# A change to a kernel

A Trainium2 kernel in Tile for eight cores. Each change is traced through the code before it is run; then its result is given, and at the end why.

## The inputs

From the reference program:

~~~python
kernel_name = 'mk_metaformer_d1_conv_nchw512_r4_dc0041'
~~~

The reference program's inputs, by name, type and shape, before any split over the cores:

~~~text
x: bfloat16 [16, 128, 28, 28]
L0_conv_dw_w: bfloat16 [128, 1, 3, 3]
L0_conv_dw_b: bfloat16 [128]
L0_conv_bn1_g: bfloat16 [128]
L0_conv_bn1_b: bfloat16 [128]
L0_conv_bn1_m: bfloat16 [128]
L0_conv_bn1_v: bfloat16 [128]
L0_conv_pw_w: bfloat16 [128, 128, 1, 1]
L0_conv_pw_b: bfloat16 [128]
L0_conv_bn2_g: bfloat16 [128]
L0_conv_bn2_b: bfloat16 [128]
L0_conv_bn2_m: bfloat16 [128]
L0_conv_bn2_v: bfloat16 [128]
L0_ffn_Wr: bfloat16 [128, 8]
L0_ffn_W1: bfloat16 [8, 128, 512]
L0_ffn_b1: bfloat16 [8, 512]
L0_ffn_W2: bfloat16 [8, 512, 128]
L0_ffn_b2: bfloat16 [8, 128]
~~~

## The kernel

This version passes the check below.

~~~python
import numpy as np
import ml_dtypes
from concourse import bass, mybir
from concourse.libnrt import get_dma_mask_from_physical, logical_to_physical_core_id, CoreAddress
F32 = mybir.dt.float32
BF = mybir.dt.bfloat16
U32 = mybir.dt.uint32
ACT = mybir.ActivationFunctionType
OP = mybir.AluOpType
AX = mybir.AxisListType
NCH = 16
CT = 98
KS = 24
NE = 8
D = 128
TOK = NCH * CT
CAP = 1024
ITERS = 3
KP = 32
PAY = 26
GROUPS = [list(range(8))]
def input_shard_spec():
    return {"x": (("core_a", "core_b", "hbm"), None, None, None)}
def _const_table():
    p = np.arange(128)
    cols = {}
    cols["ident"] = np.eye(128)
    cols["mean"] = np.full((128, 128), 1.0 / 128)
    cols["g8"] = (p[:, None] % 8 == p[None, :] % 8)
    chunk = 4 * (p // 8 % 4) + p // 32
    cols["s16"] = (chunk[:, None] == np.arange(16)[None, :])
    cols["me"] = (p[:, None] % 8 == np.arange(8)[None, :])
    cols["mc4"] = (chunk[:, None] % 4 == np.arange(4)[None, :])
    sel = np.zeros((128, 4, 8))
    sel[p, chunk // 4, p % 8] = 1
    cols["selge"] = sel.reshape(128, 32)
    cols["cent"] = np.eye(128) - 1.0 / 128
    cols["mc16"] = (p[:, None] // 8 == np.arange(16)[None, :])
    cols["io98"] = np.tile(np.arange(98.0)[None, :], (128, 1))
    off, at = {}, 0
    for k, v in cols.items():
        off[k] = (at, at + v.shape[1])
        at += v.shape[1]
    arr = np.concatenate([np.asarray(v, np.float32) for v in cols.values()], 1)
    return arr.astype(ml_dtypes.bfloat16), off
def _const32():
    p = np.arange(128)
    cols = {}
    cols["iop"] = p[:, None].astype(np.float32)
    st = np.zeros((128, ITERS, 3), np.float32)
    for k in range(ITERS):
        for i in range(3):
            st[:, k, i] = (i + 1) * 4.0 ** -(k + 1)
    cols["step"] = st.reshape(128, -1)
    cols["ident"] = np.eye(128)
    cols["g8"] = (p[:, None] % 8 == p[None, :] % 8)
    cols["g8m"] = (p[:, None] % 8 == p[None, :] % 8) / 128.0
    cols["mc16"] = (p[:, None] // 8 == np.arange(16)[None, :])
    cols["io16"] = np.tile(np.arange(16.0)[None, :], (128, 1))
    off, at = {}, 0
    for k, v in cols.items():
        off[k] = (at, at + v.shape[1])
        at += v.shape[1]
    return np.concatenate([np.asarray(v, np.float32) for v in cols.values()], 1), off
def kernel(tc, ins, outs):
    nc = tc.nc
    E = mybir.EngineType
    with tc.sbuf_pool(name="cst", bufs=1) as cst, tc.sbuf_pool(name="wk", bufs=1) as wk, \
            tc.sbuf_pool(name="rot", bufs=4) as rot, tc.psum_pool(name="ps", bufs=2) as ps:
        with tc.manual_schedule(engines={E.PE, E.DVE, E.Activation, E.Pool}):
            _body(tc, nc, ins, outs[0], cst, wk, rot, ps)
def _body(tc, nc, ins, out, cst, wk, rot, ps):
    PE, DV, AC, PO = nc.tensor, nc.vector, nc.scalar, nc.gpsimd
    x_d = ins["x"]
    cb_np, cbo = _const_table()
    cf_np, cfo = _const32()
    cb_d = nc.inline_tensor(cb_np, name="cb_table")
    cf_d = nc.inline_tensor(cf_np, name="cf_table")
    def bo():
        return ps.tile([128, 512], F32, name="o", bufs=3)
    def bh():
        return ps.tile([128, 512], F32, name="h", bufs=3)
    def by():
        return ps.tile([128, 512], F32, name="y", bufs=2)
    x_sb = wk.tile([128, 2, 784], BF, name="x_sb")
    cb = cst.tile([128, cb_np.shape[1]], BF, name="cb")
    cf = cst.tile([128, cf_np.shape[1]], F32, name="cf")
    dw = cst.tile([128, 9], BF, name="dw")
    prow = cst.tile([10, 128], BF, name="prow")
    pw = cst.tile([128, 128], BF, name="pw")
    wr = cst.tile([128, 8], BF, name="wr")
    b2r = cst.tile([128, 128], BF, name="b2r")
    w1 = cst.tile([128, NE, 512], BF, name="w1")
    w1l = cst.tile([128, NE, 512], BF, name="w1l")
    w1p = cst.tile([128, NE, 512], BF, name="w1p")
    w2 = cst.tile([128, NE, 4, 128], BF, name="w2")
    names = ["bn1_v", "bn2_v", "bn1_g", "bn2_g", "dw_b", "bn1_m", "bn1_b", "pw_b", "bn2_m", "bn2_b"]
    def row(eng, n):
        i = names.index(n)
        eng.dma_start(out=prow[i:i + 1, :], in_=ins["L0_conv_" + n][:].unsqueeze(0))
    nc.sync.dma_start(out=x_sb[:, 0, :], in_=x_d[0].rearrange("c h w -> c (h w)"))
    AC.dma_start(out=cb[:], in_=cb_d[:])
    PO.dma_start(out=dw[:], in_=ins["L0_conv_dw_w"][:].rearrange("c o h w -> c (o h w)"))
    nc.sync.dma_start(out=x_sb[:, 1, :], in_=x_d[1].rearrange("c h w -> c (h w)"))
    row(AC, "bn1_v")
    row(AC, "bn2_v")
    AC.preload_act_table_set("natural_log_exp_and_others")
    row(PO, "bn2_g")
    row(PO, "pw_b")
    row(PO, "bn2_m")
    for n in ["bn1_g", "dw_b", "bn1_m", "bn1_b", "bn2_b"]:
        row(nc.sync, n)
    PO.dma_start(out=pw[:], in_=ins["L0_conv_pw_w"][:].rearrange("o i h w -> o (i h w)"))
    PO.dma_start(out=wr[:], in_=ins["L0_ffn_Wr"][:])
    nc.sync.dma_start(out=cf[:], in_=cf_d[:])
    nc.sync.dma_start(out=w1[:], in_=ins["L0_ffn_W1"][:].rearrange("e d f -> d e f"))
    nc.sync.dma_start(out=w1l[0:127, :, :],
                      in_=ins["L0_ffn_W1"][:, 127, :].unsqueeze(0).to_broadcast([127, NE, 512]))
    nc.sync.dma_start(out=w1p[127:128, :, :], in_=ins["L0_ffn_b1"][:].unsqueeze(0))
    nc.sync.dma_start(out=w2[:], in_=ins["L0_ffn_W2"][:].rearrange("e (p t) d -> p e t d", t=4))
    PO.dma_start(out=b2r[:], in_=ins["L0_ffn_b2"][:].unsqueeze(0).to_broadcast([16, 8, 128]))
    def CB(k):
        return cb[:, cbo[k][0]:cbo[k][1]]
    def CF(k):
        return cf[:, cfo[k][0]:cfo[k][1]]
    wsrc = cst.tile([128, 512], BF, name="wsrc")
    DV.memset(wsrc[:], 0.0)
    eps = cst.tile([128, 4], F32, name="eps")
    DV.memset(eps[:, 0:1], 1e-6)
    DV.memset(eps[:, 1:2], 1e-5)
    DV.memset(eps[:, 2:3], float(np.float32(np.e)))
    wcf = cst.tile([128, 8], F32, name="wcf")
    wcb = cst.tile([128, 16], BF, name="wcb")
    xpad = wk.tile([128, 2, 30, 30], BF, name="xpad")
    DV.memset(xpad[:], 0.0)
    hT = [wk.tile([128, 4, 8, KP], BF, name="hT%d" % i) for i in range(3)]
    for t in hT:
        DV.memset(t[:], 0.0)
    xT = wk.tile([CT, NCH, D], BF, name="xT")
    PO.memset(xT[:, :, 127:128], 1.0)
    idxf = wk.tile([128, KP], BF, name="idxf")
    wVp = wk.tile([128, KP], BF, name="wVp")
    PO.memset(idxf[:], -1.0)
    PO.memset(wVp[:], 0.0)
    pay = wk.tile([128, PAY], F32, name="pay")
    PO.memset(pay[:, 24:26], 0.0)
    sel = cst.tile([128, NCH, CT], BF, name="sel")
    PO.tensor_copy(sel[:], CB("s16").unsqueeze(2).to_broadcast([128, NCH, CT]))
    b2c = cst.tile([128, NCH, D], BF, name="b2c")
    def w1sub(e):
        PO.tensor_tensor(w1p[0:127, e, :], w1[0:127, e, :], w1l[0:127, e, :], OP.subtract)
    prm = cst.tile([128, 10], F32, name="prm")
    P_ = {n: prm[:, i:i + 1] for i, n in enumerate(names)}
    sc = cst.tile([128, 8], F32, name="sc")
    bias1, bias2 = sc[:, 0:1], sc[:, 1:2]
    inv = sc[:, 6:8]
    inv1, inv2 = sc[:, 6:7], sc[:, 7:8]
    diag = cst.tile([128, 9, 128], BF, name="diag")
    pws = cst.tile([128, 128], BF, name="pws")
    pwt = cst.tile([128, 128], BF, name="pwt")
    h1 = wk.tile([128, 2, 784], BF, name="h1")
    am = wk.tile([128, 8], F32, name="am")
    pwm = wk.tile([128, 2, 128], BF, name="pwm")
    h2 = wk.tile([128, 2, 784], F32, name="h2")
    xcs, sqs, vps, rss, cps, pps = {}, {}, {}, {}, {}, {}
    def hs(i):
        return slice(392 * i, 392 * i + 392)
    warm = bh()
    for _ in range(7):
        PE.matmul(warm[:, 0:512], lhsT=wsrc[:, 0:128], rhs=wsrc[:], start=True, stop=True)
    def cen(i):
        xcs[i] = bo() if i < 3 else by()
        PE.matmul(xcs[i][:, 0:392], lhsT=CB("cent"), rhs=x_sb[:, i // 2, hs(i % 2)], start=True, stop=True)
    def sq(i):
        sqs[i] = rot.tile([128, 392], BF, name="sq")
        AC.activation(sqs[i][:], xcs[i][:, 0:392], ACT.Square)
    def var(i):
        vps[i] = bh()
        PE.matmul(vps[i][:, 0:392], lhsT=CB("mean"), rhs=sqs[i][:], start=True, stop=True)
    def ln(i):
        rss[i] = rot.tile([128, 392], F32, name="rs")
        AC.activation(rss[i][:], vps[i][:, 0:392], ACT.Ln, bias=eps[:, 0:1])
    def ex(i):
        AC.activation(rss[i][:], rss[i][:], ACT.Exp, scale=-0.5)
    def xhat(i):
        b, hh = divmod(i, 2)
        DV.scalar_tensor_tensor(xpad[:, b, 1 + 14 * hh:15 + 14 * hh, 1:29],
                                xcs[i][:, 0:392].rearrange("p (h w) -> p h w", w=28), inv1,
                                rss[i][:].rearrange("p (h w) -> p h w", w=28), OP.mult, OP.mult)
    def conv(i, t0=0, t1=9):
        b, hh = divmod(i, 2)
        if t0 == 0:
            cps[i] = bo()
        for t in range(t0, t1):
            dy, dx = divmod(t, 3)
            PE.matmul(cps[i][:, 0:392].rearrange("p (h w) -> p h w", w=28), lhsT=diag[:, t, :],
                      rhs=xpad[:, b, 14 * hh + dy:14 * hh + dy + 14, dx:dx + 28], start=t == 0, stop=t == 8)
    def h1e(i):
        b, hh = divmod(i, 2)
        AC.activation(h1[:, b, hs(hh)], cps[i][:, 0:392], ACT.Relu, bias=bias1)
    def max1(i):
        b, hh = divmod(i, 2)
        jk = rot.tile([128, 392], BF, name="jk1")
        DV.tensor_scalar(jk[:], h1[:, b, hs(hh)], 1.0, am[:, i - 1:i] if hh else 0.0, OP.mult, OP.max,
                         accum_out=am[:, i:i + 1])
    def mask1(b):
        DV.scalar_tensor_tensor(pwm[:, b, :], am[:, 2 * b + 1:2 * b + 2].to_broadcast([128, 128]), 4.0, pwt[:],
                                OP.is_ge, OP.mult)
    def pwc(b):
        for hh in range(2):
            i = 2 * b + hh
            pps[i] = bh()
            PE.matmul(pps[i][:, 0:392], lhsT=pwm[:, b, :], rhs=h1[:, b, hs(hh)], start=True, stop=True)
    def h2e(i):
        AC.activation(h2[:, i // 2, hs(i % 2)], pps[i][:, 0:392], ACT.Relu, bias=bias2)
    def max2(i):
        b, hh = divmod(i, 2)
        jk = rot.tile([128, 392], BF, name="jk1")
        DV.tensor_scalar(jk[:], h2[:, b, hs(hh)], 1.0, am[:, 3 + i:4 + i] if hh else 0.0, OP.mult, OP.max,
                         accum_out=am[:, 4 + i:5 + i])
    cm = wk.tile([128, 2, 128], BF, name="cm")
    wcm = wk.tile([128, 2, 16], BF, name="wcm")
    dm = wk.tile([128, 2, 128], BF, name="dm")
    def mk_(dst, src, b):
        DV.scalar_tensor_tensor(dst, am[:, 5 + 2 * b:6 + 2 * b].to_broadcast(list(dst.shape)), 0.001, src,
                                OP.is_ge, OP.mult)
    def maskw(b):
        mk_(cm[:, b, :], CB("cent"), b)
        mk_(wcm[:, b, :], wcb[:], b)
    mkc = wk.tile([128, 2], F32, name="mkc")
    def maskd(b):
        DV.tensor_scalar(mkc[:, b:b + 1], am[:, 5 + 2 * b:6 + 2 * b], 0.001, None, OP.is_ge)
        mk_(dm[:, b, :], CB("ident"), b)
    t32 = wk.tile([128, 4, 2, CT], F32, name="t32")
    def resid(q):
        b, hh = divmod(q, 2)
        sl = slice(392 * hh, 392 * hh + 196)
        DV.scalar_tensor_tensor(t32[:, q, :, :].rearrange("p c j -> p (c j)"), h2[:, b, sl], mkc[:, b:b + 1],
                                x_sb[:, b, sl], OP.mult, OP.add)
    def dummy(tile, n, w=512):
        for _ in range(n):
            PE.matmul(tile[:, 0:w], lhsT=wsrc[:, 0:128], rhs=wsrc[:, 0:w], start=True, stop=True)
    h2h = wk.tile([128, TOK], BF, name="h2h")
    h2l = wk.tile([128, TOK], BF, name="h2l")
    ssq = wk.tile([CT, NCH], F32, name="ssq")
    rstd = wk.tile([CT, NCH], F32, name="rstd")
    LT = wk.tile([CT, NCH, 8], F32, name="LT")
    LP = wk.tile([CT, 4, 4, 8], F32, name="LP")
    xf = x_sb[:].rearrange("p b s -> p (b s)")
    cts = {}
    tk = {}
    def hi_(eng, i):
        if eng is AC:
            AC.activation(h2h[:, hs(i)], pps[i][:, 0:392], ACT.Relu, bias=bias2)
        else:
            eng.tensor_copy(h2h[:, hs(i)], h2[:, i // 2, hs(i % 2)])
    def lo_(eng, i):
        eng.tensor_tensor(h2l[:, hs(i)], h2[:, i // 2, hs(i % 2)], h2h[:, hs(i)], OP.subtract)
    def tok_mm(q, part):
        if part == 0:
            cts[q] = bo() if q < 3 else bh()
        src = (xf, h2h, h2l)[part]
        cen_, wca = (CB("cent"), wcb) if part == 0 else (cm[:, q // 2, :], wcm[:, q // 2, :])
        for k in range(4):
            c = 4 * q + k
            sl = slice(CT * c, CT * c + CT)
            n = 8 if part == 2 else 16
            lo8 = tk["ps"][0:CT, 16 * c:16 * c + n]
            PE.matmul(cts[q][0:CT, 128 * k:128 * k + 128], lhsT=src[:, sl], rhs=cen_,
                      start=part == 0 and k == 0, stop=part == 2 and k == 3)
            if part == 0 and q < 2 or part == 1 and q >= 2:
                PE.matmul(lo8, lhsT=xf[:, sl], rhs=wcb[:], start=c % 8 == 0, stop=False)
            if part:
                PE.matmul(lo8, lhsT=src[:, sl], rhs=wca[:, 0:n], start=False, stop=part == 2 and c % 8 == 7)
    s2 = {}
    def sqa(q, acc):
        s2[q] = rot.tile([CT, 512], F32, name="s2")
        if acc:
            for k in range(4):
                AC.activation(s2[q][:, 128 * k:128 * k + 128], cts[q][0:CT, 128 * k:128 * k + 128], ACT.Square,
                              accum_out=ssq[:, 4 * q + k:4 * q + k + 1])
        else:
            AC.activation(s2[q][:], cts[q][0:CT, :], ACT.Square)
    def red(q):
        DV.tensor_reduce(ssq[:, 4 * q:4 * q + 4], s2[q][:].rearrange("p (k d) -> p k d", d=D), AX.X, OP.add)
    def rst(b):
        bs = slice(8 * b, 8 * b + 8)
        AC.activation(rstd[:, bs], ssq[:, bs], ACT.Ln, bias=eps[0:CT, 1:2], scale=1.0 / D)
        AC.activation(rstd[:, bs], rstd[:, bs], ACT.Exp, scale=-0.5)
    def ltn(b):
        bs = slice(8 * b, 8 * b + 8)
        tv = tk["ps"][0:CT, 128 * b:128 * b + 128].rearrange("p (c h e) -> p c h e", h=2, e=8)
        DV.tensor_reduce(LT[:, bs, :], tv.rearrange("p c h e -> p c e h"), AX.X, OP.add)
    def ltm(b):
        bs = slice(8 * b, 8 * b + 8)
        DV.tensor_tensor(LP[:, :, 2 * b:2 * b + 2, :].rearrange("p r q e -> p q r e"),
                         LT[:, bs, :].rearrange("p (q r) e -> p q r e", r=4),
                         rstd[:, bs].rearrange("p (q r) -> p q r", r=4).unsqueeze(3).to_broadcast([CT, 2, 4, 8]),
                         OP.mult)
    def xte(q, ks=range(4)):
        for k in ks:
            c = 4 * q + k
            AC.activation(xT[:, c, 0:127], cts[q][0:CT, 128 * k:128 * k + 127], ACT.Copy, scale=rstd[:, c:c + 1])
    def xted(q):
        for k in range(4):
            c = 4 * q + k
            DV.tensor_scalar(xT[:, c, 0:127], cts[q][0:CT, 128 * k:128 * k + 127], rstd[:, c:c + 1], None, OP.mult)
    for t in range(9):
        DV.tensor_scalar(diag[:, t, :], CB("ident"), dw[:, t:t + 1], None, OP.mult)
    cen(0)
    cen(1)
    cen(2)
    cen(3)
    sq(0)
    sq(1)
    var(0)
    var(1)
    c0 = bh()
    pp = by()
    PE.matmul(pp[:, 0:10], lhsT=prow[:], rhs=CB("ident")[0:10, 0:10], start=True, stop=True)
    PE.matmul(pp[:, 16:24], lhsT=CB("mean"), rhs=wr[:], start=True, stop=True)
    DV.tensor_copy(prm[:], pp[:, 0:10])
    tl = rot.tile([128, 2], F32, name="tl")
    ln(0)
    ln(1)
    AC.activation(tl[:], prm[:, 0:2], ACT.Ln, bias=eps[:, 1:2])
    ex(0)
    AC.activation(tl[:], tl[:], ACT.Exp, scale=-0.5)
    ex(1)
    sq(2)
    sq(3)
    DV.tensor_mul(inv, tl[:], prm[:, 2:4])
    DV.tensor_scalar(pws[:], pw[:], inv2, None, OP.mult)
    xhat(0)
    DV.tensor_sub(sc[:, 4:5], P_["dw_b"], P_["bn1_m"])
    DV.tensor_sub(sc[:, 5:6], P_["pw_b"], P_["bn2_m"])
    xhat(1)
    dummy(c0, 9)
    PE.matmul(pp[:, 128:256], lhsT=pws[:], rhs=CB("ident"), start=True, stop=True)
    cps[0] = bo()
    for t in range(3):
        PE.matmul(cps[0][:, 0:392].rearrange("p (h w) -> p h w", w=28), lhsT=diag[:, t, :],
                  rhs=xpad[:, 0, 0:14, t:t + 28], start=t == 0, stop=False)
    var(2)
    var(3)
    conv(0, 3)
    DV.scalar_tensor_tensor(bias1, sc[:, 4:5], inv1, P_["bn1_b"], OP.mult, OP.add)
    DV.scalar_tensor_tensor(bias2, sc[:, 5:6], inv2, P_["bn2_b"], OP.mult, OP.add)
    DV.tensor_copy(pwt[:], pp[:, 128:256])
    DV.tensor_sub(wcf[:], wr[:], pp[:, 16:24])
    DV.tensor_copy(wcb[:, 0:8], wcf[:])
    DV.tensor_sub(wcb[:, 8:16], wcf[:], wcb[:, 0:8])
    ln(2)
    ln(3)
    ex(2)
    ex(3)
    xhat(2)
    xhat(3)
    h1e(0)
    conv(1)
    max1(0)
    h1e(1)
    max1(1)
    mask1(0)
    conv(2)
    pwc(0)
    conv(3)
    h1e(2)
    max1(2)
    h2e(0)
    max2(0)
    h2e(1)
    max2(1)
    maskw(0)
    h1e(3)
    max1(3)
    mask1(1)
    PO.tensor_tensor(b2c[:], b2r[:].unsqueeze(1).to_broadcast([128, NCH, D]),
                     CB("s16").unsqueeze(2).to_broadcast([128, NCH, D]), OP.mult)
    w1sub(0)
    w1sub(1)
    hi_(PO, 0)
    lo_(PO, 0)
    hi_(PO, 1)
    lo_(PO, 1)
    w1sub(2)
    tk["ps"] = by()
    tok_mm(0, 0)
    tok_mm(1, 0)
    tok_mm(2, 0)
    pwc(1)
    h2e(2)
    h2e(3)
    max2(2)
    tok_mm(3, 0)
    tok_mm(0, 1)
    tok_mm(1, 1)
    tok_mm(0, 2)
    tok_mm(1, 2)
    hi_(AC, 3)
    max2(3)
    maskw(1)
    hi_(PO, 2)
    lo_(PO, 2)
    lo_(DV, 3)
    w1sub(3)
    w1sub(4)
    w1sub(5)
    w1sub(6)
    w1sub(7)
    tok_mm(2, 1)
    tok_mm(3, 1)
    tok_mm(2, 2)
    tok_mm(3, 2)
    sqa(0, True)
    sqa(1, True)
    rst(0)
    maskd(0)
    maskd(1)
    for q in range(4):
        resid(q)
    xted(0)
    ltn(0)
    ltm(0)
    ltn(1)
    sqa(2, False)
    red(2)
    sqa(3, True)
    rst(1)
    ltm(1)
    l_ps = by()
    dmy = bh()
    dummy(dmy, 6)
    PE.transpose(l_ps[:, 0:CT], LP[:].rearrange("p r q e -> p (r q e)"), CF("ident")[0:CT, 0:CT])
    dummy(dmy, 9)
    xte(1)
    L = wk.tile([128, CT], F32, name="L")
    V, S = pay[:, 0:24], pay[:, 24:25]
    idx = wk.tile([128, KS], U32, name="idx")
    nv0 = wk.tile([128, 1], F32, name="nv0")
    cur = l_ps[:, 0:CT]
    for r in range(3):
        v8 = V[:, 8 * r:8 * r + 8]
        DV.max(v8, cur)
        if r == 0:
            DV.tensor_scalar(nv0[:], V[:, 0:1], -1.0, None, OP.mult)
        if r < 2:
            nxt = rot.tile([128, CT], F32, name="lrep")
            DV.match_replace(nxt[:], v8, cur, -3.0e38)
        DV.max_index(idx[:, 8 * r:8 * r + 8], v8, cur)
        if r < 2:
            cur = nxt[:]
    eL = wk.tile([128, CT], F32, name="eL")
    eV = wk.tile([128, KS], F32, name="eV")
    AC.activation(eL[:], l_ps[:, 0:CT], ACT.Exp, bias=nv0[:], accum_out=S)
    AC.copy(L[:], l_ps[:, 0:CT])
    xte(2)
    AC.activation(eV[:], V, ACT.Exp, bias=nv0[:])
    G = wk.tile([128, 8, PAY], F32, name="G")
    with tc.collective(replica_groups=GROUPS, shared_outs=[G[:]], sems=1) as cc:
        inc = cc.remote_dma_broadcast_einops(G[:], pay[:], remote_sem=cc.sems[0], repeat="R p f -> S p R f")
        cc.wait_inc(cc.sems[0], inc, acquire=[G[:]])
    GV = G[:, :, 0:24]
    AC.preload_act_table_set("gelu_and_others")
    xte(3)
    DV.tensor_copy(idxf[:, 0:KS], idx[:])
    R = wk.tile([128, NE, KS], BF, name="R")
    DV.tensor_tensor(R[:], idxf[:, 0:KS].unsqueeze(1).to_broadcast([128, NE, KS]),
                     CB("me").unsqueeze(2).to_broadcast([128, NE, KS]), OP.mult)
    ix4 = wk.tile([128, 4, KP], BF, name="ix4")
    DV.tensor_tensor(ix4[:], idxf[:].unsqueeze(1).to_broadcast([128, 4, KP]),
                     CB("mc4").unsqueeze(2).to_broadcast([128, 4, KP]), OP.mult)
    Pm = wk.tile([CT, NCH, NE * KS], BF, name="Pm")
    X = wk.tile([128, NE, NCH, KS], BF, name="X")
    ibs, xss = {}, {}
    def cks(j):
        return [8 * (j // 4) + j % 4 + 4 * k for k in range(2)]
    def pmv(j):
        return Pm[:, 8 * (j // 4):8 * (j // 4) + 8, :].rearrange("p (k b) s -> p k b s", b=4)[:, :, j % 4, :]
    def ib_a():
        for j in range(4):
            ibs[j] = bo() if j < 3 else by()
        for k in range(2):
            for j in range(4):
                rs = slice(32 * j, 32 * j + 32)
                PE.matmul(ibs[j][0:CT, 192 * k:192 * k + 192], lhsT=sel[rs, cks(j)[k], :],
                          rhs=R[rs, :, :].rearrange("p e k -> p (e k)"), start=True, stop=True,
                          tile_position=(32 * j, 0))
    def ib(j):
        ibs[j] = bo()
        for k, c in enumerate(cks(j)):
            PE.matmul(ibs[j][0:CT, 192 * k:192 * k + 192], lhsT=sel[:, c, :],
                      rhs=R[:].rearrange("p e k -> p (e k)"), start=True, stop=True)
    def pm(j):
        DV.tensor_scalar(pmv(j), ibs[j][0:CT, 0:384].rearrange("p (k s) -> p k s", k=2),
                         CF("iop")[0:CT, :], None, OP.is_equal)
    def xs(j):
        xss[j] = bh() if j % 2 else by()
        for k, c in enumerate(cks(j)):
            PE.matmul(xss[j][:, 192 * k:192 * k + 192], lhsT=xT[:, c, :], rhs=Pm[:, c, :],
                      start=True, stop=True)
    def xe(j):
        hf, par = divmod(j, 4)
        AC.copy(X[:, :, 8 * hf:8 * hf + 8, :].rearrange("p e (k b) s -> p k b e s", b=4)[:, :, par, :, :],
                xss[j][:, 0:384].rearrange("p (k e s) -> p k e s", k=2, e=NE))
    PT = wk.tile([128, 32, CT], BF, name="PT")
    def ptb(j):
        PO.tensor_scalar(PT[:, j, :], CB("io98"), icol[:, j:j + 1], None, OP.is_equal)
    icol = wk.tile([128, 32], F32, name="icol")
    ic_ps = bh()
    ib_a()
    PE.matmul(ic_ps[:, 0:32], lhsT=ix4[:].rearrange("p c k -> p (c k)"), rhs=CB("selge"), start=True, stop=True)
    pm(0)
    DV.tensor_copy(icol[:], ic_ps[:, 0:32])
    pm(1)
    xs(0)
    xe(0)
    pm(2)
    xs(1)
    xe(1)
    pm(3)
    xs(2)
    xe(2)
    xs(3)
    xe(3)
    st = {}
    def pre_a():
        m78 = wk.tile([128, 2], F32, name="m78")
        DV.tensor_reduce(m78[:], G[:, :, 7:9].rearrange("p r k -> p k r"), AX.X, OP.add)
        st["b_ps"] = bo()
        PE.matmul(st["b_ps"][:, 0:2], lhsT=CF("g8m"), rhs=m78[:], start=True, stop=True)
    def pre_b():
        mm = wk.tile([128, 2], F32, name="mm")
        gg = wk.tile([128, 2], F32, name="gg")
        DV.tensor_copy(mm[:], st["b_ps"][:, 0:2])
        DV.tensor_scalar(gg[:, 1:2], mm[:, 0:1], mm[:, 1:2], 1.9, OP.subtract, OP.mult)
        DV.scalar_tensor_tensor(gg[:, 0:1], gg[:, 1:2], -1.3 / 1.9, mm[:, 0:1], OP.mult, OP.add)
        steps = wk.tile([128, ITERS, 3], F32, name="steps")
        DV.tensor_scalar(steps[:].rearrange("p k i -> p (k i)"), CF("step"), gg[:, 1:2], None, OP.mult)
        st.update(steps=steps, lo=gg[:, 0:1])
    def count_v(k):
        cn = rot.tile([128, 3], BF, name="cn")
        for i in range(3):
            jk = rot.tile([128, 8, KS], BF, name="jk")
            DV.scalar_tensor_tensor(jk[:], GV, st["lo"],
                                    st["steps"][:, k, i:i + 1].unsqueeze(2).to_broadcast([128, 8, KS]),
                                    OP.subtract, OP.is_ge, accum_out=cn[:, i:i + 1])
        st["cn"] = cn
    def count_p(n=3, pad=0):
        st["n_ps"] = bo()
        for _ in range(pad):
            PE.matmul(st["n_ps"][:, 128:512], lhsT=wsrc[:, 0:128], rhs=wsrc[:, 0:384], start=True, stop=True)
        PE.matmul(st["n_ps"][:, 0:n], lhsT=CB("g8"), rhs=st["cn"][:, 0:n], start=True, stop=True)
    def update(k):
        jn = rot.tile([128, 4], F32, name="jn")
        lo2 = rot.tile([128, 1], F32, name="lo2")
        DV.tensor_scalar(jn[:, 0:3], st["n_ps"][:, 0:3], CAP - 0.5, 0.0, OP.is_ge, OP.add, accum_out=jn[:, 3:4])
        DV.scalar_tensor_tensor(lo2[:], jn[:, 3:4], st["steps"][:, k, 0:1], st["lo"], OP.mult, OP.add)
        st["lo"] = lo2[:]
    def gmax_v():
        gm = wk.tile([128, 1], F32, name="gm")
        gmx = wk.tile([128, 16], BF, name="gmx")
        DV.tensor_reduce(gm[:], G[:, :, 0:1], AX.XY, OP.max)
        DV.tensor_scalar(gmx[:], CB("mc16"), gm[:], None, OP.mult)
        st["gmx"] = gmx
    def gmax_p():
        st["g_ps"] = bo()
        PE.matmul(st["g_ps"][:, 0:16], lhsT=CB("g8"), rhs=st["gmx"][:], start=True, stop=True)
    def pre_e():
        ng = wk.tile([128, 1], F32, name="ng")
        m9 = wk.tile([128, 9], F32, name="m9")
        e8 = wk.tile([128, 9], F32, name="e8")
        DV.tensor_reduce(ng[:], st["g_ps"][:, 0:16], AX.X, OP.max)
        DV.tensor_scalar(m9[:, 0:8], G[:, :, 0:1].squeeze(2), ng[:], None, OP.subtract)
        DV.tensor_scalar(m9[:, 8:9], V[:, 0:1], ng[:], None, OP.subtract)
        PO.tensor_tensor(e8[:], eps[:, 2:3].to_broadcast([128, 9]), m9[:], OP.pow)
        st.update(e8=e8)
    def z_v():
        e8 = st["e8"]
        zr = wk.tile([128, 8], F32, name="zr")
        zp = wk.tile([128, 1], F32, name="zp")
        zh = wk.tile([128, 2], BF, name="zh")
        DV.scalar_tensor_tensor(zr[:], e8[:, 0:8], 1.0, G[:, :, 24:25].squeeze(2), OP.mult, OP.mult, accum_out=zp[:])
        DV.tensor_copy(zh[:, 0:1], zp[:])
        DV.tensor_sub(zh[:, 1:2], zp[:], zh[:, 0:1])
        st["zh"] = zh
    def z_p():
        st["z_ps"] = bo()
        PE.matmul(st["z_ps"][:, 0:2], lhsT=CB("g8"), rhs=st["zh"][:], start=True, stop=True)
    eVf = wk.tile([128, KS], F32, name="eVf")
    eLf = wk.tile([128, CT], F32, name="eLf")
    def z_e():
        fz = wk.tile([128, 2], F32, name="fz")
        DV.tensor_reduce(fz[:, 0:1], st["z_ps"][:, 0:2], AX.X, OP.add)
        DV.reciprocal(fz[:, 0:1], fz[:, 0:1])
        DV.tensor_mul(fz[:, 1:2], fz[:, 0:1], st["e8"][:, 8:9])
        DV.tensor_scalar(eVf[:], eV[:], fz[:, 1:2], None, OP.mult)
        DV.tensor_scalar(eLf[:], eL[:], fz[:, 1:2], None, OP.mult)
    Dg = wk.tile([128, 8, KS], F32, name="Dg")
    DVl = wk.tile([128, KS], F32, name="DVl")
    DLl = wk.tile([128, CT], F32, name="DLl")
    s16 = wk.tile([128, 16], F32, name="s16")
    def fin_a():
        w = st["steps"][:, ITERS - 1, 0:1]
        Qv = wk.tile([128, 8, KS], F32, name="Qv")
        q8 = wk.tile([128, 8], F32, name="q8")
        qx = wk.tile([128, 16, 8], F32, name="qx")
        DV.tensor_scalar(Dg[:], GV, st["lo"], None, OP.subtract)
        DV.scalar_tensor_tensor(Qv[:], Dg[:], w, Dg[:], OP.is_lt, OP.mult)
        DV.max(q8[:], Qv[:].rearrange("p r k -> p (r k)"))
        DV.tensor_tensor(qx[:], q8[:].unsqueeze(1).to_broadcast([128, 16, 8]),
                         CF("mc16").unsqueeze(2).to_broadcast([128, 16, 8]), OP.mult)
        st["qx"] = qx
        cn = rot.tile([128, 3], BF, name="cn")
        jk = rot.tile([128, 8, KS], BF, name="jk")
        DV.tensor_scalar(jk[:], Dg[:], w, 0.0, OP.is_ge, OP.add, accum_out=cn[:, 0:1])
        st["cn"] = cn
    def fin_p():
        st["q_ps"] = bo()
        PE.matmul(st["q_ps"][:, 0:128], lhsT=CF("g8"), rhs=st["qx"][:].rearrange("p c i -> p (c i)"),
                  start=True, stop=True)
        count_p(1)
    def fin_b():
        q2 = wk.tile([128, 128], F32, name="q2")
        mi = wk.tile([128, 1], F32, name="mi")
        th = wk.tile([128, 1], F32, name="th")
        thr = wk.tile([128, 1], F32, name="thr")
        qp = st["q_ps"][:, 0:128]
        DV.max(s16[:, 0:8], qp)
        DV.tensor_scalar(DVl[:], V, st["lo"], None, OP.subtract)
        DV.match_replace(q2[:], s16[:, 0:8], qp, -3.0e38)
        DV.tensor_scalar(mi[:], st["n_ps"][:, 0:1], -1.0, CAP - 1.0, OP.mult, OP.add)
        DV.max(s16[:, 8:16], q2[:])
        DV.tensor_scalar(DLl[:], L[:], st["lo"], None, OP.subtract)
        jp = wk.tile([128, 16], F32, name="jp")
        DV.scalar_tensor_tensor(jp[:], CF("io16"), mi[:], s16[:], OP.is_equal, OP.mult, accum_out=th[:])
        DV.scalar_tensor_tensor(thr[:], st["steps"][:, ITERS - 1, 0:1], -1e-6, th[:], OP.mult, OP.add)
        st["thr"] = thr
    PTw = wk.tile([128, 32, CT], BF, name="PTw")
    wd = wk.tile([128, CT], BF, name="wd")
    wcol = wk.tile([128, 32], F32, name="wcol")
    def weights():
        thr = st["thr"]
        DV.scalar_tensor_tensor(wVp[:, 0:KS], DVl[:], thr[:], eVf[:], OP.is_ge, OP.mult)
        wv4 = wk.tile([128, 4, KP], BF, name="wv4")
        DV.tensor_tensor(wv4[:], wVp[:].unsqueeze(1).to_broadcast([128, 4, KP]),
                         CB("mc4").unsqueeze(2).to_broadcast([128, 4, KP]), OP.mult)
        st["wv4"] = wv4
        DV.scalar_tensor_tensor(wd[:], DLl[:], thr[:], eLf[:], OP.is_ge, OP.mult)
    def weights_p():
        wc_ps = bo()
        PE.matmul(wc_ps[:, 0:32], lhsT=st["wv4"][:].rearrange("p c k -> p (c k)"), rhs=CB("selge"),
                  start=True, stop=True)
        DV.tensor_copy(wcol[:], wc_ps[:, 0:32])
    def ptw(eng, g, lo=0, hi=8):
        a, b = 8 * g + lo, 8 * g + hi
        eng.tensor_tensor(PTw[:, a:b, :], PT[:, a:b, :],
                          wcol[:, a:b].unsqueeze(2).to_broadcast([128, hi - lo, CT]), OP.mult)
    Y = wk.tile([128, 4, NE, D], BF, name="Y")
    yps = {}
    def ffn1(u):
        hf, e = divmod(u, NE)
        h = hT[u % 3]
        for pr in range(2):
            hp = bh()
            for k in range(2):
                ft = 2 * pr + k
                PE.matmul(hp[:, 256 * k:256 * k + 192], lhsT=w1p[:, e, :].rearrange("d (p t) -> d p t", t=4)[:, :, ft],
                          rhs=X[:, e, 8 * hf:8 * hf + 8, :].rearrange("p c k -> p (c k)"), start=True, stop=True)
            AC.activation(h[:, 2 * pr:2 * pr + 2, :, 0:KS],
                          hp[:].rearrange("p (t s) -> p t s", t=2)[:, :, 0:192].rearrange(
                              "p t (c k) -> p t c k", k=KS), ACT.Gelu)
    def ffn2(u):
        hf, e = divmod(u, NE)
        h = hT[u % 3]
        yps[u] = by()
        for g in range(2):
            for ft in range(4):
                PE.matmul(yps[u][:, 128 * g:128 * g + 128],
                          lhsT=h[:, ft, 4 * g:4 * g + 4, :].rearrange("p c k -> p (c k)"),
                          rhs=w2[:, e, ft, :], start=ft == 0, stop=ft == 3)
    def yev(u, eng):
        hf, e = divmod(u, NE)
        o_, i_ = Y[:, 2 * hf:2 * hf + 2, e, :], yps[u][:, 0:256].rearrange("p (g d) -> p g d", d=D)
        if eng is DV:
            DV.tensor_copy(o_, i_)
        else:
            AC.copy(o_, i_)
    ob = wk.tile([128, TOK], BF, name="ob")
    cps_ = {}
    def comb_a(hf, g):
        if (hf, g) == (1, 1):
            cps_[3] = [bh(), bh(), by(), by()]
        elif g == 0:
            cps_[2 * hf] = [bo(), bo(), bo(), bh()]
            cps_[2 * hf + 1] = cps_[2 * hf]
    def comb_t(hf, g):
        for si, src in enumerate((xf, h2h)):
            for c4 in range(2, 4):
                c = 8 * hf + 4 * g + c4
                PE.matmul(cps_[2 * hf + g][c4][:, 98 * g:98 * g + 98], lhsT=dm[:, hf, :] if si else CB("ident"),
                          rhs=src[:, CT * c:CT * c + CT], start=si == 0, stop=False)
    def comb_y(hf, g):
        for c4 in range(4):
            c, rs = 8 * hf + 4 * g + c4, slice(32 * c4, 32 * c4 + 32)
            PE.matmul(cps_[2 * hf + g][c4][:, 98 * g:98 * g + 98], lhsT=b2c[rs, c, :], rhs=wd[rs, :],
                      start=c4 < 2, stop=False, tile_position=(32 * c4, 0))
        for e in range(NE):
            for c4 in range(4):
                rs = slice(32 * c4, 32 * c4 + 32)
                PE.matmul(cps_[2 * hf + g][c4][:, 98 * g:98 * g + 98], lhsT=Y[rs, 2 * hf + g, e, :],
                          rhs=PTw[rs, 8 * (2 * hf + g) + e, :], start=False,
                          stop=e == NE - 1, tile_position=(32 * c4, 0))
    def comb_o(hf, g, n=1):
        for c4 in range(4):
            c = 8 * hf + 4 * g + c4
            o_ = ob[:, 784 * hf:784 * hf + 784].rearrange("p (g c j) -> p g c j", g=2, c=4)[:, g:g + n, c4, :]
            i_ = cps_[2 * hf + g][c4][:, 98 * g:98 * g + 98 * n].rearrange("p (g j) -> p g j", j=CT)
            if c4 < 2:
                DV.tensor_tensor(o_, i_, t32[:, 2 * hf + g:2 * hf + g + n, c4, :], OP.add)
            else:
                AC.copy(o_, i_)
    def gx(j):
        xs(j)
        xe(j)
    def dpt(j):
        DV.tensor_scalar(PT[:, j, :], CB("io98"), icol[:, j:j + 1], None, OP.is_equal)
    for j in range(12):
        ptb(j)
    pre_a()
    ib(4)
    ib(5)
    pm(4)
    pre_b()
    count_v(0)
    gmax_v()
    P_, A_, B_ = {}, {}, {}
    P_[0] = [lambda: count_p(3, 3), lambda: pm(5), lambda: update(0), lambda: count_v(1)]
    A_[0] = [lambda: ib(6), lambda: ib(7), gmax_p, pre_e]
    A_[0] += [lambda j=j: ptb(j) for j in range(12, 24)]
    B_[0] = [lambda: gx(4)]
    A_[1] = [count_p, lambda: pm(6), lambda: update(1), lambda: count_v(2)]
    B_[1] = [lambda: gx(5)]
    A_[2] = [count_p, lambda: pm(7), lambda: update(2), fin_a, z_v]
    B_[2] = [lambda: gx(6)]
    B_[3] = [lambda: gx(7)]
    P_[4] = [fin_p, z_p, z_e, fin_b, weights]
    B_[5] = [weights_p, lambda: ptw(PO, 1, 4, 8), lambda: ptw(DV, 0), lambda: ptw(DV, 1, 0, 4)]
    B_[5] += [lambda j=j: ptb(j) for j in range(24, 28)]
    A_[9] = [lambda: comb_a(0, 0), lambda: comb_t(0, 0), lambda: comb_y(0, 0), lambda: comb_t(0, 1),
             lambda: comb_y(0, 1), lambda: comb_o(0, 0, 2)]
    B_[9] = [lambda j=j: dpt(j) for j in range(28, 32)]
    B_[9] += [lambda: ptw(DV, 2, 0, 4), lambda: ptw(PO, 2, 4, 8)]
    B_[11] = [lambda: ptw(DV, 3)]
    B_[14] = [lambda: comb_a(1, 0), lambda: comb_t(1, 0)]
    dvy = {6, 7, 8, 10, 11, 12, 14}
    ffn1(0)
    for u in range(16):
        for f in P_.get(u, []):
            f()
        if u + 1 < 16:
            ffn1(u + 1)
        for f in A_.get(u, []):
            f()
        if u:
            yev(u - 1, DV if u - 1 in dvy else AC)
        ffn2(u)
        for f in B_.get(u, []):
            f()
    yev(15, AC)
    comb_y(1, 0)
    comb_o(1, 0)
    comb_a(1, 1)
    comb_t(1, 1)
    comb_y(1, 1)
    comb_o(1, 1)
    recv = wk.tile([128, 8, TOK], BF, name="recv")
    pid = nc.sync.partition_id()
    pieces = [(0, 784), (784, 392), (1176, 392)]
    with tc.collective(replica_groups=GROUPS, shared_outs=[recv[:]], sems=len(pieces)) as cc:
        for pc, (at, n) in enumerate(pieces):
            hf, q = divmod(at, 784)
            hs_ = slice(at, at + n)
            for arm in tc.SwitchCoreId([mybir.EngineType.Pool], n=128):
                rank = arm.logical % 8
                p0 = logical_to_physical_core_id(arm.logical - rank, arm.node_id_4)
                dst = CoreAddress.from_physical(p0)
                mask = get_dma_mask_from_physical(int(arm) % 128, p0)
                cc.remote_dma(recv[:, rank, hs_], ob[:, hs_], remote_sem=cc.sems[pc], pid=dst.pnc,
                              routing_id=dst.rid, dma_engine_mask=mask)
                if rank == 0:
                    tot = 0
                    for r in range(8):
                        pr = logical_to_physical_core_id(arm.logical + r, arm.node_id_4)
                        tot += bin(get_dma_mask_from_physical(pr, p0)).count("1")
                    cc.wait_inc(cc.sems[pc], tot, acquire=[recv[:, :, hs_]])
            nc.sync.dma_start(out=out[hf:16:2].rearrange("r c h w -> c r (h w)")[:, :, q:q + n],
                              in_=recv[:, :, hs_], cond=pid == 0)
~~~

## The check

Each version is built for the chip and then run in the instruction-level simulator with its race detector on. The run must end, and the outputs must be finite and agree with the reference within bounds. A version can fail by a data race, a semaphore race, a deadlock, NaN or inf, wrong values, a read of memory that it has not written, or a refusal by the build. The simulator fills memory that was never written with NaN and refuses most reads of bytes that still belong to an earlier tile. Tile gives a tile its slot at its first write; tiles of one tag take their slots in the order in which the code first writes them, while other ready work may be reordered; a deadlock over slots is found when the kernel is built.

## Change 1, to the kernel above

~~~diff
--- before.py
+++ after.py
@@ -503,6 +503,12 @@
         hf, par = divmod(j, 4)
         AC.copy(X[:, :, 8 * hf:8 * hf + 8, :].rearrange("p e (k b) s -> p k b e s", b=4)[:, :, par, :, :],
                 xss[j][:, 0:384].rearrange("p (k e s) -> p k e s", k=2, e=NE))
+    st = {}
+    def pre_a():
+        m78 = wk.tile([128, 2], F32, name="m78")
+        DV.tensor_reduce(m78[:], G[:, :, 7:9].rearrange("p r k -> p k r"), AX.X, OP.add)
+        st["b_ps"] = bo()
+        PE.matmul(st["b_ps"][:, 0:2], lhsT=CF("g8m"), rhs=m78[:], start=True, stop=True)
     PT = wk.tile([128, 32, CT], BF, name="PT")
     def ptb(j):
         PO.tensor_scalar(PT[:, j, :], CB("io98"), icol[:, j:j + 1], None, OP.is_equal)
@@ -516,19 +522,18 @@
     xs(0)
     xe(0)
     pm(2)
+    dummy(dmy, 2)
     xs(1)
     xe(1)
     pm(3)
+    dummy(dmy, 2)
     xs(2)
     xe(2)
+    pre_a()
+    ib(4)
+    ib(5)
     xs(3)
     xe(3)
-    st = {}
-    def pre_a():
-        m78 = wk.tile([128, 2], F32, name="m78")
-        DV.tensor_reduce(m78[:], G[:, :, 7:9].rearrange("p r k -> p k r"), AX.X, OP.add)
-        st["b_ps"] = bo()
-        PE.matmul(st["b_ps"][:, 0:2], lhsT=CF("g8m"), rhs=m78[:], start=True, stop=True)
     def pre_b():
         mm = wk.tile([128, 2], F32, name="mm")
         gg = wk.tile([128, 2], F32, name="gg")
@@ -727,26 +732,23 @@
         DV.tensor_scalar(PT[:, j, :], CB("io98"), icol[:, j:j + 1], None, OP.is_equal)
     for j in range(12):
         ptb(j)
-    pre_a()
-    ib(4)
-    ib(5)
-    pm(4)
     pre_b()
     count_v(0)
+    pm(4)
     gmax_v()
     P_, A_, B_ = {}, {}, {}
-    P_[0] = [lambda: count_p(3, 3), lambda: pm(5), lambda: update(0), lambda: count_v(1)]
-    A_[0] = [lambda: ib(6), lambda: ib(7), gmax_p, pre_e]
+    P_[0] = [lambda: count_p(3, 3), lambda: update(0), lambda: count_v(1), lambda: pm(5)]
+    A_[0] = [lambda: ib(6), lambda: ib(7), gmax_p, lambda: gx(4)]
     A_[0] += [lambda j=j: ptb(j) for j in range(12, 24)]
-    B_[0] = [lambda: gx(4)]
-    A_[1] = [count_p, lambda: pm(6), lambda: update(1), lambda: count_v(2)]
+    A_[1] = [lambda: count_p(3, 1), lambda: update(1), lambda: count_v(2), lambda: pm(6), pre_e]
     B_[1] = [lambda: gx(5)]
-    A_[2] = [count_p, lambda: pm(7), lambda: update(2), fin_a, z_v]
+    A_[2] = [lambda: count_p(3, 1), lambda: update(2), fin_a, lambda: pm(7), z_v]
     B_[2] = [lambda: gx(6)]
     B_[3] = [lambda: gx(7)]
-    P_[4] = [fin_p, z_p, z_e, fin_b, weights]
-    B_[5] = [weights_p, lambda: ptw(PO, 1, 4, 8), lambda: ptw(DV, 0), lambda: ptw(DV, 1, 0, 4)]
-    B_[5] += [lambda j=j: ptb(j) for j in range(24, 28)]
+    A_[4] = [fin_p, fin_b]
+    A_[5] = [z_p, z_e, weights]
+    B_[6] = [weights_p, lambda: ptw(PO, 1, 4, 8), lambda: ptw(DV, 0), lambda: ptw(DV, 1, 0, 4)]
+    B_[6] += [lambda j=j: ptb(j) for j in range(24, 28)]
     A_[9] = [lambda: comb_a(0, 0), lambda: comb_t(0, 0), lambda: comb_y(0, 0), lambda: comb_t(0, 1),
              lambda: comb_y(0, 1), lambda: comb_o(0, 0, 2)]
     B_[9] = [lambda j=j: dpt(j) for j in range(28, 32)]
@@ -776,7 +778,7 @@
     comb_o(1, 1)
     recv = wk.tile([128, 8, TOK], BF, name="recv")
     pid = nc.sync.partition_id()
-    pieces = [(0, 784), (784, 392), (1176, 392)]
+    pieces = [(392 * k, 392) for k in range(4)]
     with tc.collective(replica_groups=GROUPS, shared_outs=[recv[:]], sems=len(pieces)) as cc:
         for pc, (at, n) in enumerate(pieces):
             hf, q = divmod(at, 784)
~~~

### Trace

1. The hunks in order.
 - First hunk: `st = {}` and `pre_a` are defined earlier. They touch `m78` (SBUF) and one `bo()` tile, tag "o".
 - Second hunk: two `dummy(dmy, 2)` calls go between `xs(0)`/`xs(1)` and `xs(1)`/`xs(2)`. They write a tag "h" bank. `pre_a()`, `ib(4)` and `ib(5)` move ahead of `xs(3)`, which takes three "o" tiles earlier on the PE queue.
 - Third hunk, lead-in: `pm(4)` moves behind `count_v(0)`.
 - Third hunk, tables for units 0 to 2: `pm(5)` goes behind `update(0)`, `pm(6)` behind `update(1)` and `pm(7)` behind `fin_a`. `pre_e` moves from `A_[0]` to the end of `A_[1]`. `gx(4)` moves from `B_[0]` to `A_[0]`, tag "y". `count_p` gains one pad matmul in units 1 and 2.
 - Third hunk, later units: the threshold and softmax tail moves to `A_[4]`, `A_[5]` and `B_[6]`.
 - Fourth hunk: `pieces` becomes four blocks of 392, with four semaphores.

2. The early `pre_a`: does it read anything unwritten? `G` is acquired by `cc.wait_inc(cc.sems[0], inc, acquire=[G[:]])`, which stands well above. `CF("g8m")` comes from the `cf` load. `st` is created before its first use. Nothing else defines `st` between the two places. This closes.

3. The dummies on `dmy`: do they collide over tag "h", which has three slots? The late "h" tiles are `cts[3]`, `dmy`, `ic_ps`, `xss[1]` and `xss[3]`.
 - `cts[3]`, `dmy` and `ic_ps` fill the three slots. `xss[1]` needs one freed, and `xte(3)` ends `cts[3]`; it is an ACT instruction written before `xe(0)` and waits on nothing later.
 - The second pair of dummies writes `dmy` after `xs(1)`, so `dmy` must still own its slot then. It does, because its release depends on all its accessors.
 - `xss[3]` is written after the last dummy, and `ic_ps` is released by `DV.tensor_copy(icol[:], ic_ps[:, 0:32])`.
 - Operands are `wsrc`, memset at the start, with N = 512 in one bank. That is legal, and there is no cycle.

4. Tag "o" through the lead-in, three slots (`bufs=3`). `ib_a` takes `ibs[0]`, `ibs[1]`, `ibs[2]`. In first-write order the next tiles are `b_ps`, `ibs[4]` and `ibs[5]`. They need `pm(0)`, `pm(1)` and `pm(2)` done. All three sit on DVE ahead of `m78`'s reduce, and none needs `b_ps`. `pre_b` then reads `b_ps`, and `pm(4)` reads `ibs[4]`. No wait points backwards.

5. Unit 0, tag "o". `P_[0]` runs `count_p(3, 3)`, whose `n_ps` takes the slot of `b_ps`, freed by `DV.tensor_copy(mm[:], st["b_ps"][:, 0:2])`. Held now: `ibs[4]` (free after `pm(4)`), `ibs[5]` and `n_ps`.
 - DVE continues with `update(0)`, `count_v(1)`, `pm(5)`. `update(0)` waits only for the `n_ps` matmul, which has its slot.
 - `A_[0]` then runs `ib(6)`, `ib(7)`, `gmax_p`, hence three `bo()` tiles: `ibs[6]`, `ibs[7]`, `g_ps`. They take the slots freed by `pm(4)`, `update(0)` and `pm(5)`. All are reached, so unit 0 completes.
 - At its end the three slots hold `ibs[6]`, `ibs[7]` and `g_ps`. Their only readers are `pm(6)`, `pm(7)` and `pre_e` respectively.

6. Unit 1, tag "o". Is a slot free for the next `n_ps`? The new list is `A_[1] = [lambda: count_p(3, 1), lambda: update(1), lambda: count_v(2), lambda: pm(6), pre_e]`.
 - `count_p(3, 1)` calls `st["n_ps"] = bo()`, and its first write is the pad matmul into columns 128:512. That matmul needs one of the three slots.
 - `ibs[6]` is freed by `pm(6)`, which is fourth in this list. `g_ps` is freed by `DV.tensor_reduce(ng[:], st["g_ps"][:, 0:16], AX.X, OP.max)` in `pre_e`, fifth. `ibs[7]` is freed by `pm(7)` in `A_[2]`.
 - All three are DVE instructions behind `update(1)`, whose first line reads `st["n_ps"][:, 0:3]`.
 - The ring is: the PE pad matmul waits for a slot; the slot waits for `pm(6)`, `pre_e` or `pm(7)`; those wait behind `update(1)` on DVE; `update(1)` waits for the `n_ps` matmul on PE.

7. Can DVE run `pm(6)` first? The body runs under `tc.manual_schedule(engines={E.PE, E.DVE, E.Activation, E.Pool})`, which names DVE, so its instructions keep the written order. The PSUM page of the Trainium skill also calls VectorE's queue strict FIFO. The ring therefore does not depend on timing.

8. Why did the earlier order avoid it? There `A_[0]` ended its "o" work with `gmax_p, pre_e`. So `g_ps` was released by a DVE read that stood ahead of `update(1)`, and that slot served the next `n_ps`. Moving `pre_e` behind `update(1)`, with `pm(6)` moved there too, removes every earlier release. The count of three agrees with the passing code.

9. Moved `gx(4)`: `xs(4)` uses chunks 8 and 12 of `Pm`, written by `pm(4)` in the lead-in, and takes a "y" slot ahead of `yps[0]`. `xe(4)` on ACT releases it. `ffn1` of units 0 to 7 reads only chunks 0 to 7, and `ffn1(8)` comes at u = 7, after `gx(7)` in `B_[3]`. No fault here.

10. The tail: `fin_p` reads `st["qx"]` and `st["cn"]` from `fin_a` in unit 2. `fin_b` reads `q_ps` and `n_ps`. `z_p` reads `zh` from `z_v`, whose `e8` comes from `pre_e` in unit 1. `weights` follows `z_e` and `fin_b`. `wcol` and the `ptw` calls of `B_[6]` precede the combination in `A_[9]`. Data order holds.

11. Output pieces: starts 0, 392, 784 and 1176 give (hf, q) = (0, 0), (0, 392), (1, 0), (1, 392). `sems=len(pieces)` gives one semaphore each, and `tot` is computed per piece as before. Blocks are disjoint and cover 1568 columns. This closes.

12. Weighing: the one fault is step 6, a closed wait between PE and DVE over the three "o" slots in unit 1. It is certain under the written order, and a deadlock over slots is found when the kernel is built, before any value is computed. The forecast is a deadlock.

Verdict before the run: it deadlocks (chance of passing: 4 in 100).

### Result

The version deadlocked.

~~~text
concourse.bass_interp.DeadlockException: Deadlock detected!
Tile o_739 (needed by I-740, InstMatmult from kernel.py::557) is waiting for a slot of tag 'o' (without tag= or offset=, a tile's tag is its name) of pool 'ps' (bufs=3); all of that tag's slots are held by o_698, o_701, o_704.
If the tiles on a line above must be live at the same time, raise bufs= for their tag or give some of them another tag.
Core 0, ins I-741, InstMatmult from kernel.py::558 deadlocked waiting for instruction I-740, InstMatmult from kernel.py::557 to start in instruction I-741
Core 0, ins I-744, InstTensorScalarPtr from kernel.py::562 deadlocked waiting for instruction I-741, InstMatmult from kernel.py::558 to complete in instruction I-744
Core 0, ins I-744, InstTensorScalarPtr from kernel.py::562 deadlocked waiting for instruction I-740, InstMatmult from kernel.py::557 to complete in instruction I-744
Core 0, ins I-745, InstTensorScalarPtr from kernel.py::563 deadlocked waiting for instruction I-744, InstTensorScalarPtr from kernel.py::562 to complete in instruction I-745
Core 0, ins I-748, InstTensorScalarPtr from kernel.py::550 deadlocked waiting for instruction I-745, InstTensorScalarPtr from kernel.py::563 to complete in instruction I-748
Core 0, ins I-750, InstTensorScalarPtr from kernel.py::550 deadlocked waiting for instruction I-745, InstTensorScalarPtr from kernel.py::563 to complete in instruction I-750
Core 0, ins I-750, InstTensorScalarPtr from kernel.py::550 deadlocked waiting for instruction I-748, InstTensorScalarPtr from kernel.py::550 to start in instruction I-750
Core 0, ins I-752, InstTensorScalarPtr from kernel.py::550 deadlocked waiting for instruction I-750, InstTensorScalarPtr from kernel.py::550 to start in instruction I-752
Core 0, ins I-753, InstTensorScalarPtr from concourse/kern
~~~

## Trying a fix

Step 6 found it. Tile o_739 is unit 1's `n_ps`; I-740 is its pad matmul, I-741 the counting matmul, and I-744 and I-745 are `update(1)`. Holders o_698, o_701 and o_704 are `ibs[6]`, `ibs[7]` and `g_ps`. Moving `gmax_p` beside the delayed `pre_e` leaves `n_ps` a slot.

~~~diff
--- before.py
+++ after.py
@@ -739,7 +739,7 @@
     P_, A_, B_ = {}, {}, {}
     P_[0] = [lambda: count_p(3, 3), lambda: update(0), lambda: count_v(1), lambda: pm(5)]
-    A_[0] = [lambda: ib(6), lambda: ib(7), gmax_p, lambda: gx(4)]
+    A_[0] = [lambda: ib(6), lambda: ib(7), lambda: gx(4)]
     A_[0] += [lambda j=j: ptb(j) for j in range(12, 24)]
-    A_[1] = [lambda: count_p(3, 1), lambda: update(1), lambda: count_v(2), lambda: pm(6), pre_e]
+    A_[1] = [lambda: count_p(3, 1), lambda: update(1), lambda: count_v(2), lambda: pm(6), gmax_p, pre_e]
     B_[1] = [lambda: gx(5)]
     A_[2] = [lambda: count_p(3, 1), lambda: update(2), fin_a, lambda: pm(7), z_v]
~~~

Unit 1 now starts with only `ibs[6]` and `ibs[7]` unread, so `n_ps` can take the slot that `update(0)` or `pm(5)` frees. `g_ps` then takes the one freed by `update(1)` or `pm(6)`, and unit 2's `n_ps` has a released slot too. `e8` still precedes `z_v`, and no tile is added. The remaining risk is a fault in the early `pre_a`, the later tail or the four output pieces that the build stop hid; their recounted orders close. Chance of passing: 88 in 100.

The patched version passed the check.

The run confirms that the build finds a slot for every "o" tile and that the outputs pass; it was not run on a chip. The patch cures the fault and keeps every reordering of the change. It gives up the early `gmax_p`: its matmul now stands behind unit 1's count, waits for a slot that `update(1)` or `pm(6)` frees, and holds `ffn2(1)` behind it on PE. No other place needs mending.

## Why change 1 failed

The deciding rule is that a slot is reused only after its holder's last access, here its only reader. It comes from how Tile hands out slots, and the manual order on DVE turns it into a ring.

In the kernel before the change, `pre_e` followed `gmax_p` in `A_[0]`. Its read of `g_ps` stood ahead of `update(1)` on DVE and freed a slot for unit 1's count. `pm(6)` stood ahead of `update(1)` there too, so either release alone would have kept the ring open.

On a chip. The build stops while the instructions are being ordered, so no program exists and nothing reaches a chip.

The trace in hindsight. The decisive steps are 5 to 7, and they hold: step 5 lists the three holders, step 6 finds each one's only reader behind `update(1)`, and step 7 shows that the manual DVE order keeps it so. Step 8 names the two calls, `pre_e` and `pm(6)`, whose moves removed every earlier release.

The failed run left steps 9 to 11 untested, since the build stopped. The patched version keeps the early `gx(4)`, the later tail and the four pieces, and its pass supports their closing under the check.

To carry over. When a consumer on an in-order engine is moved behind a step that needs a new tile of the same tag, list the holders of that tag at that point and check that at least one holder's last use does not wait, through data, slots or engine order, for that step.
